# A change to a kernel

A Trainium2 kernel in raw Bass. Each change is traced through the code before it is run; then its result is given, and at the end why.

## The inputs

The reference program's inputs, by name, type and shape:

~~~text
x: float32 [2, 512, 128]
ctx_1024: float32 [2, 32, 128]
mask_BxS2_bf1: bool [2, 32]
g_xattn: float32 [1]
g_ffn: float32 [1]
L0_xattn_ln_x_g: float32 [128]
L0_xattn_ln_x_b: float32 [128]
L0_xattn_ln_l_g: float32 [128]
L0_xattn_ln_l_b: float32 [128]
L0_xattn_qn_g: float32 [64]
L0_xattn_kn_g: float32 [64]
L0_xattn_Wq: float32 [128, 1024]
L0_xattn_Wkv: float32 [128, 2048]
L0_xattn_Wout: float32 [1024, 128]
L0_xattn_bout: float32 [128]
L0_ffn_kernel_router_DE: float32 [128, 8]
L0_ffn_kernel_gating_EDF: float32 [8, 128, 256]
L0_ffn_kernel_up_EDF: float32 [8, 128, 256]
L0_ffn_kernel_down_EFD: float32 [8, 256, 128]
~~~

## The kernel

This version passes the check below. Parts that the changes do not touch are left out, as marked.

~~~python
from contextlib import ExitStack
import concourse.bass as bass
from concourse import mybir
P = 128
F32 = mybir.dt.float32
F32R = mybir.dt.float32r
F16 = mybir.dt.float16
BF16 = mybir.dt.bfloat16
U8 = mybir.dt.uint8
ALU = mybir.AluOpType
ACT = mybir.ActivationFunctionType
AX_X = mybir.AxisListType.X
# ... lines 13 to 16 left out
def flamingo_gated_block(nc, x, ctx_in, mask, g_xattn, g_ffn, ln_x_g, ln_x_b, ln_l_g, ln_l_b, qn_g, kn_g,
                         Wq, Wkv, Wout, bout, router, w_gate, w_up, w_down, out):
    B, N, D = x.shape
    C = ctx_in.shape[1]
    DH = qn_g.shape[0]
    INNER = Wq.shape[1]
    H = INNER // DH
    HG = 4
    NG = H // HG
    GC = HG * DH
    QT = N // P
    T = B * QT
# ... lines 29 to 35 left out
    E, _, F = w_gate.shape
    FC = F // P
    W3 = 3 * GC
    with ExitStack() as ctx:
        def sb(name, shape, dt):
            return ctx.enter_context(nc.sbuf_tensor(name, shape, dt))
        def ps(name, shape, dt):
            return ctx.enter_context(nc.psum_tensor(name, shape, dt))
        def sem(name):
            return ctx.enter_context(nc.semaphore(name))
        scores = [ps(f"scores{k}", [P, 1024], F32) for k in range(2)]
        turned = ps("turned", [P, 512], F32)
        attn_o = ps("attn_o", [P, 512], F32)
        proj_qk = ps("proj_qk", [P, 512], F32)
        proj_v = ps("proj_v", [P, 512], F32)
        x_sb = sb("x_sb", [P, T, D], F32)
        ctx_sb = sb("ctx_sb", [B * C, D], F32)
# ... lines 53 to 55 left out
        bout_b = sb("bout_b", [P, D], F32)
        gates = sb("gates", [P, 2], F32)
        gates_t = sb("gates_t", [P, 2], F32)
        mask_u8 = sb("mask_u8", [1, B * C], U8)
        mask_row = sb("mask_row", [1, B * C], BF16)
        ones_row = sb("ones_row", [1, P], BF16)
        ident = sb("ident", [P, P], F32)
# ... lines 63 to 73 stand in the diff
        stats = sb("stats", [P, T + 1, 6], F32)
        moments = sb("moments", [P, T + 1, 2], F32)
        ln_v = sb("ln_v", [P, 8, QT], F32)
        ln_l = sb("ln_l", [P, 8, QT], F32)
        ln_e = sb("ln_e", [P, 8, QT], F32)
        ln_t = sb("ln_t", [P, 8, 3, QT], F32)
# ... lines 80 to 89 stand in the diff
        rms_l = sb("rms_l", [P, 2, 8], F32)
        rms_e = sb("rms_e", [P, 2, 8], F32)
# ... lines 92 to 95 left out
        v_ctx = [sb(f"v_ctx{k}", [C, HG, 2, DH], F16) for k in range(B)]
        q_st = [sb(f"q_st{k}", [P, HG, N], F16) for k in range(B)]
# ... lines 98 to 107 left out
        probs_c = [sb(f"probs_c{k}", [P, HG * C], F32) for k in range(2)]
# ... lines 109 to 111 left out
        o_sb = sb("o_sb", [P, T * INNER], F32)
        oT = [q_st[k][:, :, :].rearrange("p h n -> p (h n)").bitcast(F32) for k in range(2)]
        spare = [probs[k][:, :, :].rearrange("p h n -> p (h n)") for k in range(2)]
# ... lines 115 to 129 stand in the diff
        x_in, ctx_inn, gains_in = sem("x_in"), sem("ctx_inn"), sem("gains_in")
        x_in2 = sem("x_in2")
        w0_in, w_in, rest_in, moe_in = sem("w0_in"), sem("w_in"), sem("rest_in"), sem("moe_in")
# ... lines 133 to 141 stand in the diff
                                                        ("rms_step", "norm_ok", "gain_ok", "qkhi_ok", "qklo_ok"))
        qkT_ok, qkst_ok, v_mm, vhi_ok, vlo_ok = (sem(n) for n in ("qkT_ok", "qkst_ok", "v_mm", "vhi_ok", "vlo_ok"))
        ksw_ok, vbd_ok = sem("ksw_ok"), sem("vbd_ok")
        s_ok, max_ok, exp_ok, pT_ok, raw_ok, phi_ok, plo_ok, pv_ok = (sem(n) for n in (
            "s_ok", "max_ok", "exp_ok", "pT_ok", "raw_ok", "phi_ok", "plo_ok", "pv_ok"))
# ... lines 147 to 158 stand in the diff
                if per * i + c > 0:
                    eng.wait_ge(s, per * i + c)
            else:
                eng.wait_ge(s, i * per + max(c, 1))
        FIRST = 9
        QK_SLOT = [-7, -4, -1, 2, 5]
        V_SLOT = [2, 5, 8, 11, 14]
        T_SLOT = [s + 7 for s in QK_SLOT]
# ... lines 167 to 173 stand in the diff
        def qk_bank(i, u, t):
            return (scores[1][:, 512:1024], scores[0][:, 0:512], scores[0][:, 512:1024], scores[1][:, 0:512],
                    proj_qk[:, :])[t] if is_first(i, u) else proj_qk[:, :]
        def turn_bank(i, u, t):
            return ((attn_o, turned)[t % 2] if is_first(i, u) else proj_v)[:, :].bitcast(F16)
        def is_item(i, n):
            return not isinstance(i, int) or 0 <= PER * i + n < ITEMS
        def units_at(i, n):
            for u, s in ((n // UNIT + 1, n % UNIT), (n // UNIT + 2, n % UNIT - UNIT)):
                if s >= QK_SLOT[0] and (not isinstance(i, int) or 0 <= B * i + u < UNITS):
                    yield u, s
        def tiles_at(i, n, slots, lag):
            for u, s in units_at(i, n):
                for t, at in enumerate(slots):
# ... lines 188 to 191 left out
        def run_slots(eng, slot):
            for n in range(FIRST_QK[0], FIRST):
                slot(0, n)
            with eng.Fori(0, NG - 1) as i:
                for n in range(FIRST, FIRST + PER):
                    slot(i, n)
            for n in range(FIRST, PER + 8):
                slot(NG - 1, n)
        def rows_cols(t):
            return (C, GC) if t == 0 else (P, 0)
# ... lines 202 to 209 left out
        GP = PER // HG
        CH_B0A, CH_CTX, CH_B0B, CH_B1A, CH_B1B, CH_2A, CH_2B = range(7)
# ... lines 212 to 229 stand in the diff
        OUT_SLOT = [22, 25, 28, 31]
        NORM_SLOT = OUT_SLOT[-1] + 4
        def turned_o(j):
            return proj_v[:, 0:HALF] if j < 2 * QT else scores[j % 4 // 2][:, j % 2 * 512:j % 2 * 512 + HALF]
        def oT_half(j):
            return oT[0 if j < 2 * QT else j // 2 % 2][:, j % 2 * HALF:(j % 2 + 1) * HALF]
        def y_bank(t):
            return (proj_qk if t < QT or t % 2 == 0 else proj_v)[:, 0:D]
        def out_step(i, n, lag):
            return [t for t in range(QT) if isinstance(i, int) and i == NG - 1 and n == OUT_SLOT[t] + lag]
# ... lines 240 to 246 stand in the diff
            x_v = x.rearrange("b (t p) d -> p (b t) d", p=P)
            sp.dma_start(x_sb[:, 0:QT, :], x_v[:, 0:QT, :]).then_inc(x_in, 16)
            wq_v = Wq.rearrange("d (g c) -> d g c", g=NG)
            wkv_v = Wkv.rearrange("d (k g c) -> d k g c", k=2, g=NG)
            w_v = wqkv[:, :].rearrange("p (g k c) -> p g k c", g=NG, k=3)
            for k, g in enumerate((ln_l_g, ln_l_b, ln_x_g, ln_x_b)):
                sp.dma_start(gains[:, k:k + 1], g.unsqueeze(1)).then_inc(gains_in, 16)
            sp.dma_start(w_v[:, 0, 0, :], wq_v[:, 0, :]).then_inc(w0_in, 16)
            sp.dma_start(w_v[:, 0, 1:3, :], wkv_v[:, :, 0, :]).then_inc(w0_in, 16)
            sp.dma_start(x_sb[:, QT:T, :], x_v[:, QT:T, :]).then_inc(x_in2, 16)
# ... lines 257 to 259 left out
            sp.dma_start(w_v[:, 1:NG, 0, :], wq_v[:, 1:NG, :]).then_inc(w_in, 16)
            sp.dma_start(w_v[:, 1:NG, 1, :], wkv_v[:, 0, 1:NG, :]).then_inc(w_in, 16)
            sp.dma_start(w_v[:, 1:NG, 2, :], wkv_v[:, 1, 1:NG, :]).then_inc(w_in, 16)
            sp.dma_start(bout_b[:, :], bout.partition_broadcast(P)).then_inc(rest_in, 16)
            sp.dma_start(wr[:, :], router).then_inc(rest_in, 16)
            sp.dma_start(wout[:, :, :], Wout.rearrange("(c p) d -> p c d", p=P)).then_inc(rest_in, 16)
            sp.dma_start(wg[:, :].rearrange("p (e f) -> p e f", e=E), w_gate.rearrange("e d f -> d e f")).then_inc(moe_in, 16)
            sp.dma_start(wu[:, :].rearrange("p (e f) -> p e f", e=E), w_up.rearrange("e d f -> d e f")).then_inc(moe_in, 16)
            sp.dma_start(wd[:, :].rearrange("p (e c d) -> p e c d", e=E, c=FC),
                         w_down.rearrange("e (c p) d -> p e c d", p=P)).then_inc(moe_in, 16)
            def slot(i, n):
                for u, t, tau in tiles_at(i, n, V_SLOT, 1):
                    if t == 0:
                        if isinstance(i, int):
                            need(sp, vlo_ok, i, TP, tau + 1)
                        else:
                            need(sp, o_ok, i, GP, QT * (u - 1))
                        for h in range(HG):
                            sp.dma_start(
                                v_bd[u % B][C * h:C * (h + 1), :, DH * h:DH * (h + 1)],
                                v_ctx[u % B][:, h, :, :]).then_inc(vbd_ok, 16)
                for u, t, tau in tiles_at(i, n, T_SLOT, 1):
                    if t == TILES - 1:
                        need(sp, qkst_ok, i, TP, tau + 1)
                        sp.dma_start(k_sw[u % B][0:DH, :, :], k_st[u % B][DH:P, :, :]).then_inc(ksw_ok, 16)
                        sp.dma_start(k_sw[u % B][DH:P, :, :], k_st[u % B][0:DH, :, :]).then_inc(ksw_ok, 16)
            sp.wait_ge(const_ok, 1)
            run_slots(sp, slot)
            out_v = out.rearrange("b (t p) d -> p (b t) d", p=P)
            for half in range(B):
                sp.wait_ge(y_ok, (E - 1) * B * QT + (half + 1) * QT)
                sp.dma_start(out_v[:, half * QT:(half + 1) * QT, :], x1[:, half * QT:(half + 1) * QT, :]).then_inc(out_ok, 16)
            sp.wait_ge(out_ok, 16 * B)
        @block.gpsimd
        def _(pool):
            nc.gpsimd.memset(ident[:, :], 0.0).then_inc(const_z, 1)
            nc.gpsimd.memset(ones_row[:, :], 1.0)
            for e in range(E):
                nc.gpsimd.memset(falling[:, e:e + 1], float(E - e))
# ... lines 299 to 321 stand in the diff
                        q = qk[tau % 2][:, 0:GC].rearrange("p (h d) -> p h d", d=DH)
                        nc.gpsimd.tensor_tensor(q, q, head_gain[:, :].unsqueeze(1).broadcast_to([P, HG, DH]),
                                                ALU.mult).then_inc(gain_ok, 1)
                for u, t, tau in [x for lag in (4, 5) for x in tiles_at(i, n, QK_SLOT, lag)
                                  if is_first(i, x[0]) == (lag == 4)]:
                    rows, c0 = rows_cols(t)
                    need(pool, qkhi_ok, i, TP, tau + 1)
                    hl = qk_hl[tau % 2]
                    nc.gpsimd.tensor_tensor(
                        hl[0:rows, c0 // DH:8, 1, :], qk[tau % 2][0:rows, c0:512].rearrange("p (h d) -> p h d", d=DH),
                        hl[0:rows, c0 // DH:8, 0, :], ALU.subtract).then_inc(qklo_ok, 1)
                for k, is_ctx in steps_of(i, n - 3):
                    w = P if is_ctx else 512
                    need(pool, phi_ok, i, KP, k + 1)
                    need(pool, pv_ok, i, KP, k + 1 - SPLIT)
# ... lines 337 to 352 stand in the diff
            act.dma_start(gates[:, 1:2], g_ffn.partition_broadcast(P)).then_inc(gates_in, 16)
            act.dma_start(ctx_sb[:, :], ctx_in.rearrange("b c d -> (b c) d")).then_inc(ctx_inn, 16)
            nc.scalar.preload_act_table_set("exp_and_others")
            act.wait_ge(gates_in, 32)
            nc.scalar.activation(gates_t[:, :], gates[:, :], ACT.Tanh).then_inc(gate_ok, 1)
            nc.scalar.preload_act_table_set("natural_log_exp_and_others")
            def rsqrt_start(c):
                r, n = CHAIN_ROWS[c], CHAIN_COLS[c]
                act.wait_ge(var_ok, c + 1)
# ... lines 362 to 373 stand in the diff
            def with_gain(k, bank, cols, g):
                act.wait_ge(zT_ok, k + 1)
                w = cols.stop - cols.start
                nc.scalar.activation(lnT[:, cols], bank[:, 0:w], ACT.Identity, scale=gains[:, g:g + 1],
                                     bias=gains[:, g + 1:g + 2]).then_inc(lnT_ok, 1)
            with_gain(0, turned, slice(B * N, B * N + B * C), 2)
            with_gain(1, proj_qk, slice(0, N), 0)
            rsqrt_start(CH_B1B)
            def evacuate(j):
# ... lines 383 to 386 left out
                nc.scalar.copy(oT_half(j), turned_o(j)).then_inc(oTa_ok, 1)
# ... lines 388 to 405 stand in the diff
                nc.scalar.copy(p_raw[k % RAW][:, 0:w], turned[:, 0:w]).then_inc(raw_ok, 1)
            def slot(i, n):
# ... lines 408 to 415 stand in the diff
                    g = m // HG
# ... lines 417 to 419 left out
                    nc.scalar.activation(probs[g % 2][:, m % HG, :], scores[m % 2][:, 0:KEYS], ACT.Exp,
# ... lines 421 to 453 left out
                for u, t, tau in tiles_at(i, n, T_SLOT, 1):
# ... lines 455 to 457 left out
                    if t == 0:
                        nc.scalar.copy(k_st[u % B][:, :, N:KEYS],
                                       tr[:, 512:1024].rearrange("p (h c) -> p h c", c=P)[:, :, 0:C]).then_inc(qkst_ok, 1)
                    else:
                        cols = slice((t - 1) * P, t * P)
                        nc.scalar.copy(q_st[u % B][:, :, cols], tr[:, 0:512].rearrange("p (h c) -> p h c", c=P))
                        nc.scalar.copy(k_st[u % B][:, :, cols],
# ... lines 465 to 469 left out
                        evacuate(2 * t + h)
# ... lines 471 to 478 stand in the diff
                    second_rows(0)
# ... lines 480 to 498 stand in the diff
                nc.vector.bn_stats(stats[0:rows, k, :], src).then_inc(bn_ok, 1)
            def norm_moments(k, rows, done):
                dve.wait_ge(bn_ok, done)
# ... lines 502 to 507 left out
            def rsqrt_finish(c):
# ... lines 509 to 512 left out
                link(nc.vector.tensor_tensor(a[0], e, e, ALU.mult))
                link(nc.vector.tensor_tensor(a[1], a[0], v, ALU.mult))
                link(nc.vector.tensor_scalar(a[2], a[1], -0.5, 1.5, ALU.mult, ALU.add))
                link(nc.vector.tensor_tensor(ln_r[0:r, c, 0:n], a[2], e, ALU.mult))
            def first_norm(b, c):
                tiles = range(b * QT, (b + 1) * QT)
                dve.wait_ge(x_in if b == 0 else x_in2, 16)
                done = bn[0]
# ... lines 521 to 523 left out
                for k, t in enumerate(tiles):
                    last = norm_moments(t, P, done + k + 1)
                link(last)
                nc.vector.tensor_scalar(ln_v[:, c, :], moments[:, b * QT:(b + 1) * QT, 1], LN_EPS, None,
                                        ALU.add).then_inc(var_ok, 1)
            def second_norm(b, c1, c2):
                var = moments[:, b * QT:(b + 1) * QT, 1]
                link(nc.vector.tensor_tensor(ln_t[:, c2, 0, :], ln_r[:, c1, :], ln_r[:, c1, :], ALU.mult))
                link(nc.vector.tensor_tensor(ln_t[:, c2, 1, :], ln_t[:, c2, 0, :], var, ALU.mult))
                nc.vector.tensor_scalar(ln_v[:, c2, :], ln_t[:, c2, 1, :], LN_EPS, None, ALU.add).then_inc(var_ok, 1)
            def normalise(b, c1, c2):
                link(nc.vector.tensor_tensor(ln_s[:, b * QT:(b + 1) * QT], ln_r[:, c1, :], ln_r[:, c2, :], ALU.mult))
# ... lines 536 to 547 stand in the diff
            norm_stats(T, B * C, ctx_sb[:, :])
            bn[0] += 1
            link(norm_moments(T, B * C, bn[0]))
            nc.vector.tensor_scalar(ln_v[0:B * C, CH_CTX, 0:1], moments[0:B * C, T, 1:2], LN_EPS, None,
                                    ALU.add).then_inc(var_ok, 1)
# ... lines 553 to 555 left out
            nc.vector.tensor_scalar(z[0:B * C, T, :], ctx_sb[:, :], moments[0:B * C, T, 0:1], ln_r[0:B * C, CH_CTX, 0:1],
                                    ALU.subtract, ALU.mult).then_inc(z_ok, 1)
# ... lines 558 to 565 left out
            nc.vector.scalar_tensor_tensor(out=head_gain[:, :], in0=head_gains[:, 0, :], scalar=DH ** -0.5,
# ... lines 567 to 574 stand in the diff
                dve.wait_ge(y_mm, 2 * t + 2)
                link(nc.vector.tensor_tensor(x1_t[:, t % 2, :], y_bank(t), bout_b[:, :], ALU.add))
                nc.vector.scalar_tensor_tensor(out=x1[:, t, :], in0=x1_t[:, t % 2, :], scalar=gates_t[:, 0:1],
                                               in1=x_sb[:, t, :], op0=ALU.mult, op1=ALU.add).then_inc(x1_ok, 1)
                dve.wait_ge(x1_ok, t + 1)
                norm_stats(t, P, x1[:, t, :])
                bn[0] += 1
                link(norm_moments(t, P, bn[0]))
                if t % QT == QT - 1:
                    b = t // QT
                    nc.vector.tensor_scalar(ln_v[:, CH_2A + b, :], moments[:, b * QT:(b + 1) * QT, 1], LN_EPS, None,
                                            ALU.add).then_inc(var_ok, 1)
            def second_z(b):
                for t in range(b * QT, (b + 1) * QT):
# ... lines 589 to 599 stand in the diff
                ins.then_inc(rt_step, 1)
                dve.wait_ge(rt_step, rstep[0])
            def route(b, phase):
                tok = slice(b * QT, (b + 1) * QT)
                fall = falling[:, :].unsqueeze(1).broadcast_to([P, QT, E])
                def r(k):
                    return rt[:, k, tok, :]
                def v(k):
                    return rs[:, k, tok]
                def over(k):
# ... lines 610 to 617 stand in the diff
                    dve.wait_ge(rt_exp, 2 * b + 1)
                    rlink(nc.vector.tensor_reduce(v(1), r(1), AX_X, ALU.add))
                    rlink(nc.vector.reciprocal(v(2), v(1)))
                    rlink(nc.vector.tensor_tensor(r(4), r(1), over(2), ALU.mult))
                if phase in (1, 2):
                    second = phase - 1
                    prob, a, best, pos = r(8 if second else 4), 5 + 4 * second, 6 if second else 3, 7 if second else 0
                    rlink(nc.vector.tensor_reduce(v(best), prob, AX_X, ALU.max))
                    rlink(nc.vector.tensor_tensor(r(a), prob, over(best), ALU.is_ge))
                    rlink(nc.vector.tensor_tensor(r(a + 1), r(a), fall, ALU.mult))
                    rlink(nc.vector.tensor_reduce(v(pos), r(a + 1), AX_X, ALU.max))
                    rlink(nc.vector.tensor_tensor(r(a + 2), r(a + 1), over(pos), ALU.is_equal))
                    if second:
                        nc.vector.tensor_tensor(v(4), v(6), v(3), ALU.subtract).then_inc(rt_exp_in, 1)
                    else:
                        rlink(nc.vector.scalar_tensor_tensor(out=r(8), in0=r(7), scalar=-2.0, in1=prob, op0=ALU.mult,
                                                             op1=ALU.add))
                if phase == 3:
# ... lines 636 to 642 left out
                    nc.vector.tensor_tensor(w_tok[:, tok, :], r(13), r(14), ALU.add).then_inc(w_ok, 1)
                    dve.wait_ge(w_ok, b + 1)
            def newton_step(i, n, k):
                for u, t, tau in tiles_at(i, n, QK_SLOT, 2):
# ... lines 647 to 650 left out
                    if k == 0:
                        need(dve, re_ok, i, TP, tau + 1)
                        nc.vector.tensor_tensor(a[0], e, meansq[0:rows, tau % 2, h0:8], ALU.mult).then_inc(rms_step, 1)
                    elif k == 1:
                        need(dve, rms_step, i, 3 * TP, 3 * tau + 1)
                        nc.vector.scalar_tensor_tensor(out=a[1], in0=a[0], scalar=-0.5, in1=e, op0=ALU.mult,
                                                       op1=ALU.mult).then_inc(rms_step, 1)
                    else:
                        need(dve, rms_step, i, 3 * TP, 3 * tau + 2)
# ... lines 660 to 667 stand in the diff
                    need(dve, den_ok, i, 2 * GP, 2 * g + 2)
                    if g % QT == QT - 1 and (not isinstance(i, int) or B * i + g // QT + 2 < UNITS):
# ... lines 670 to 672 left out
                    o = o_sb[:, bass.ds(i * GC + (t * INNER + (u // B) * GC), GC)].rearrange("p (h d) -> p h d", d=DH)
                    nc.vector.tensor_tensor(o, attn_o[:, 0:GC].rearrange("p (h d) -> p h d", d=DH),
                                            inv_sums[:, g % 2, :].unsqueeze(2).broadcast_to([P, HG, DH]),
                                            ALU.mult).then_inc(o_ok, 1)
                if is_item(i, n):
                    need(dve, s_ok, i, PER, n + 1)
                    need(dve, exp_ok, i, PER, n + 1 - NM)
                    nc.vector.tensor_reduce(neg_max[:, n % NM:n % NM + 1], scores[n % 2][:, 0:KEYS], AX_X, ALU.max,
# ... lines 681 to 687 left out
                if n % HG == 1 and is_item(i, n - 2):
# ... lines 689 to 691 left out
                    nc.vector.tensor_copy(probs_c[g % 2][:, :].rearrange("p (h c) -> p h c", c=C),
                                          probs[g % 2][:, :, N:KEYS]).then_inc(pack_ok, 1)
                if n % HG == 2 and is_item(i, n - 3):
                    g = (n - 3) // HG
                    need(dve, exp_ok, i, PER, n - 2)
                    nc.vector.tensor_scalar(sums_s[:, g % 2, :], sums[:, g % SUMS, :], V_SCALE, None,
                                            ALU.mult).then_inc(den_ok, 1)
                newton_step(i, n, 1)
                for u, t, tau in tiles_at(i, n, V_SLOT, 0):
# ... lines 701 to 707 left out
                    nc.vector.scalar_tensor_tensor(out=lo, in0=p, scalar=V_SCALE, in1=hi, op0=ALU.mult,
                                                   op1=ALU.subtract).then_inc(vlo_ok, 1)
# ... lines 710 to 715 left out
                for u, t, tau in tiles_at(i, n, QK_SLOT, 2):
# ... lines 717 to 719 left out
                    nc.vector.tensor_tensor(qk[tau % 2][0:rows, c0:512].rearrange("p (h d) -> p h d", d=DH),
                                            qk_bank(i, u, t)[0:rows, c0:512].rearrange("p (h d) -> p h d", d=DH),
                                            rms_r[0:rows, tau % 2, c0 // DH:8].unsqueeze(2).broadcast_to(
                                                [rows, 8 - c0 // DH, DH]), ALU.mult).then_inc(norm_ok, 1)
# ... lines 724 to 732 left out
                for u, t, tau in tiles_at(i, n, QK_SLOT, 1):
# ... lines 734 to 737 left out
                    nc.vector.tensor_reduce(sumsq[0:rows, tau % 2, h0:8],
                                            squares[tau % 2][0:rows, c0:512].rearrange("p (h d) -> p h d", d=DH),
                                            AX_X, ALU.add).then_inc(ss_ok, 1)
                    need(dve, ss_ok, i, TP, tau + 1)
                    nc.vector.tensor_scalar(meansq[0:rows, tau % 2, h0:8], sumsq[0:rows, tau % 2, h0:8], 1.0 / DH,
                                            RMS_EPS ** 2, ALU.mult, ALU.max).then_inc(ms_ok, 1)
                if last_slots(i, n, 2):
                    rsqrt_finish(CH_2A)
                    second_z(0)
# ... lines 747 to 795 stand in the diff
            pe.wait_ge(z_ok, 1)
            nc.tensor.transpose(turned[:, 0:B * C], z[0:B * C, T, :], ident[0:B * C, 0:B * C]).then_inc(zT_ok, 1)
            def turn_rows(b, bank):
                for t in range(QT):
                    pe.wait_ge(z_ok, 1 + b * QT + t + 1)
                    last = nc.tensor.transpose(bank[:, t * P:(t + 1) * P], z[:, b * QT + t, :], ident[:, :])
                last.then_inc(zT_ok, 1)
# ... lines 803 to 815 stand in the diff
                v, (_, kind, t) = (u, jobs[k - 1]) if k else (u - 1, jobs[-1])
                need(pe, (vlo_ok, qkst_ok)[kind], i, TP, TILES * v + t + 1)
            def times_values(i, k, cols, o, vh, vl, wait, start, stop):
# ... lines 819 to 821 left out
                nc.tensor.matmul(o, hi[:, cols], vh, start=start, stop=False, skip_group_check=True)
                nc.tensor.matmul(o, hi[:, cols], vl, start=False, stop=False, skip_group_check=True)
                if wait:
                    need(pe, plo_ok, i, KP, k + 1)
                return nc.tensor.matmul(o, lo[:, cols], vh, start=False, stop=stop, skip_group_check=True)
            def turn_o(j):
                t = j // 2
                if j == 0:
                    pe.wait_ge(o_ok, NG * T - QT)
# ... lines 831 to 834 left out
                elif j == 2 * QT:
                    pe.wait_ge(o_ok, NG * T)
# ... lines 837 to 843 left out
            def project_o(j):
                t, h = j // 2, j % 2
                pe.wait_ge(oTa_ok, j + 1)
                if j == 0:
                    pe.wait_ge(rest_in, 16 * 3)
                    pe.wait_ge(norm_ok, TILES * UNITS)
                elif h == 0:
# ... lines 851 to 855 left out
            def turn_rows2(b):
                pe.wait_ge(raw_ok, NG * KP)
                for t in range(QT):
                    pe.wait_ge(z2_ok, b * QT + t + 1)
# ... lines 860 to 875 stand in the diff
                    turn_rows(1, turned)
                if (n - 5) % HG == 0 and is_item(i, n - 6):
# ... lines 878 to 880 left out
                    times_values(i, KSTEPS * ((n - 5) // HG) - 1, slice(0, P), attn_o[:, 0:GC], v_bd[u % B][:, 0, :],
                                 v_bd[u % B][:, 1, :], True, False, True).then_inc(pv_ok, 1)
                if is_item(i, n):
# ... lines 884 to 890 left out
                    s = scores[n % 2]
# ... lines 892 to 897 left out
                for u, t, tau in tiles_at(i, n, V_SLOT, 0):
                    if not is_first(i, u):
                        proj_v_free(i, u, (V_SLOT[t], 0, t))
                    elif t:
                        need(pe, vlo_ok, i, TP, tau)
                    project(i, u, t, proj_v[:, 0:GC], 2 * GC, GC).then_inc(v_mm, 1)
                if (n - 2) % HG == 0 and is_item(i, n - 3):
# ... lines 905 to 907 left out
                    nc.tensor.transpose(turned[:, 0:P], probs_c[g % 2][:, :], ident[:, :]).then_inc(pT_ok, 1)
                if is_item(i, n - 2):
# ... lines 910 to 913 left out
                    for c in range(QT):
                        last = nc.tensor.transpose(turned[:, c * P:(c + 1) * P],
# ... lines 916 to 926 stand in the diff
                    project(i, u, t, qk_bank(i, u, t)[:, c0:512], c0, 2 * GC - c0).then_inc(qk_mm, 1)
                for u, t, tau in tiles_at(i, n, T_SLOT, 0):
                    if not is_first(i, u):
                        proj_v_free(i, u, (T_SLOT[t], 1, t))
                    elif t == 1:
                        pe.wait_ge(lnT_ok, 3)
                    elif t > 1:
# ... lines 934 to 945 left out
                if is_item(i, n - 5):
# ... lines 947 to 953 left out
                    for c in range(QT):
                        vh, vl = (v_hl[u % B][:, part, c, h * DH:(h + 1) * DH] for part in range(2))
                        last = times_values(i, k, slice(c * P, (c + 1) * P), attn_o[:, h * DH:(h + 1) * DH], vh, vl,
                                            c == 0, h == 0 and c == 0, False)
                    last.then_inc(pv_ok, 1)
            run_slots(pe, slot)
# ... lines 960 to 962 left out
            for t in range(QT, T):
                if t + 1 < T:
# ... lines 965 to 967 left out
                    project_o(2 * t + h)
# ... lines 969 to 1009 stand in the diff
        'L0_ffn_kernel_down_EFD']
_OUTS = [((2, 512, 128), 'float32')]
def kernel(**inputs):
# ... lines 1013 to 1022 left out
    for k, (shape, dtype) in enumerate(_OUTS):
# ... lines 1024 to 1029 left out
~~~

## The check

Each version is built for the chip and then run in the instruction-level simulator with its race detector on. The run must end, and the outputs must be finite and agree with the reference within bounds. A version can fail by a data race, a semaphore race, a deadlock, NaN or inf, wrong values, a read of memory that it has not written, or a refusal by the build. The simulator fills memory that was never written with NaN and refuses most reads of bytes that still belong to an earlier tile. The race detector takes semaphore waits and drains, with what follows from them, as order. Queue order serves between TensorE's matmuls and transposes, except in the row-tile case below; on another engine it does not order a compute instruction's write after an earlier compute instruction's read, whatever the distance. It also counts as data races, when nothing orders them, two engines on one PSUM bank and 32-partition quadrant, reads included; two matmuls from different row tiles of one tiling mode into one bank and quadrant; and two Pool instructions in which different Q7 cores both read or both write the same 16 partitions, the cores being counted from each operand's start partition. A wait on an engine's compute instruction covers its earlier compute instructions. Most reads of SBUF or PSUM bytes last written under another tensor's name are refused, padding included.

## Change 1, to the kernel above

~~~diff
--- before.py
+++ after.py
@@ -63,11 +63,8 @@
         ident_h = sb("ident_h", [P, P], F16)
         falling = sb("falling", [P, E], F32)
         wqkv = sb("wqkv", [P, NG * W3], F32)
-        wqkv_hi = sb("wqkv_hi", [P, NG * W3], F32R)
-        wqkv_lo = sb("wqkv_lo", [P, NG * W3], F32R)
         wout = sb("wout", [P, H // 2, D], F32)
         wr = sb("wr", [P, E], F32)
-        wr_hl = sb("wr_hl", [P, 2, E], F32R)
         wg = sb("wg", [P, E * F], F32)
         wu = sb("wu", [P, E * F], F32)
         wd = sb("wd", [P, E * FC * D], F32)
@@ -80,10 +77,8 @@
         ln_r = sb("ln_r", [P, 8, QT], F32)
         ln_s = sb("ln_s", [P, T], F32)
         z = sb("z", [P, T + 1, D], F32)
-        lnT = sb("lnT", [P, B * N + B * C], F32)
         LNW = B * N + (B - 1) * C + P
-        lnT_hi = sb("lnT_hi", [P, LNW], F32R)
-        lnT_lo = sb("lnT_lo", [P, LNW], F32R)
+        lnT = sb("lnT", [P, LNW], F32)
         squares = [sb(f"squares{k}", [P, 512], F32) for k in range(2)]
         sumsq = sb("sumsq", [P, 2, 8], F32)
         meansq = sb("meansq", [P, 2, 8], F32)
@@ -115,15 +110,11 @@
         x1 = v_hl[0][:, :, :, :].rearrange("p k t c -> p (k t c)").bitcast(F32).rearrange("p (t d) -> p t d", t=T)
         x1_t = k_sw[0][:, :, :].rearrange("p h n -> p (h n)").bitcast(F32)[:, 0:2 * D].rearrange(
             "p (t d) -> p t d", t=2)
-        x2T_hi = lnT_hi
-        x2T_lo = lnT_lo
         x2T = lnT
         rt = k_st[0][:, :, :].rearrange("p h n -> p (h n)").bitcast(F32)[:, 0:16 * T * E].rearrange(
             "p (s t e) -> p s t e", s=16, t=T)
         rs = sb("rs", [P, 8, T], F32)
         w_tok = sb("w_tok", [P, T, E], F32)
-        wgu_hi = [wqkv_hi[:, 2 * F * k:2 * F * (k + 1)] for k in range(2)]
-        wgu_lo = [wqkv_lo[:, 2 * F * k:2 * F * (k + 1)] for k in range(2)]
         th = [p_raw[k] for k in range(2)]
         gt = [p_raw[2 + k] for k in range(2)]
         hid = [spare[1][:, 512 * k:512 * (k + 1)] for k in range(2)]
@@ -133,9 +124,8 @@
         const_z, const_ok, ident_h_ok = sem("const_z"), sem("const_ok"), sem("ident_h_ok")
         mask_ok, mask_f = sem("mask_ok"), sem("mask_f")
         head_gain_ok = sem("head_gain_ok")
-        whi_ok, wlo_ok = sem("whi_ok"), sem("wlo_ok")
         bn_ok, var_ok, lnl_ok, lne_ok, newton = sem("bn_ok"), sem("var_ok"), sem("lnl_ok"), sem("lne_ok"), sem("newton")
-        z_ok, zT_ok, lnT_ok, lnhi_ok, lnlo_ok = sem("z_ok"), sem("zT_ok"), sem("lnT_ok"), sem("lnhi_ok"), sem("lnlo_ok")
+        z_ok, zT_ok, lnT_ok = sem("z_ok"), sem("zT_ok"), sem("lnT_ok")
         qk_mm, sq_ok, ss_ok, ms_ok, rl_ok, re_ok = (sem(n) for n in
                                                    ("qk_mm", "sq_ok", "ss_ok", "ms_ok", "rl_ok", "re_ok"))
         rms_step, norm_ok, gain_ok, qkhi_ok, qklo_ok = (sem(n) for n in
@@ -147,12 +137,11 @@
         pack_ok, den_ok, o_ok = sem("pack_ok"), sem("den_ok"), sem("o_ok")
         oT_mm, oTa_ok, y_mm, x1_ok = (sem(n) for n in ("oT_mm", "oTa_ok", "y_mm", "x1_ok"))
         gates_in = sem("gates_in")
-        gate_ok, wr_ok = sem("gate_ok"), sem("wr_ok")
-        z2_ok, z2T_ok, x2T_ok, x2hi_ok, x2lo_ok, logit_ok = (sem(n) for n in (
-            "z2_ok", "z2T_ok", "x2T_ok", "x2hi_ok", "x2lo_ok", "logit_ok"))
+        gate_ok = sem("gate_ok")
+        z2_ok, z2T_ok, x2T_ok, logit_ok = (sem(n) for n in ("z2_ok", "z2T_ok", "x2T_ok", "logit_ok"))
         rt_step, rt_exp_in, rt_exp, w_ok = sem("rt_step"), sem("rt_exp_in"), sem("rt_exp"), sem("w_ok")
-        wsp_hi, wsp_lo, g_mm, u_mm, th_ok, gt_ok, hid_ok, d_mm, y_ok = (sem(n) for n in (
-            "wsp_hi", "wsp_lo", "g_mm", "u_mm", "th_ok", "gt_ok", "hid_ok", "d_mm", "y_ok"))
+        g_mm, u_mm, th_ok, gt_ok, hid_ok, d_mm, y_ok = (sem(n) for n in (
+            "g_mm", "u_mm", "th_ok", "gt_ok", "hid_ok", "d_mm", "y_ok"))
         out_ok = sem("out_ok")
         def need(eng, s, i, per, c):
             if isinstance(i, int):
@@ -167,7 +156,6 @@
         FIRST_QK = [s - UNIT + 3 for s in range(TILES)]
         first_shift = {id(QK_SLOT): FIRST_QK, id(T_SLOT): [s + 5 for s in FIRST_QK],
                        id(V_SLOT): [s + 7 for s in FIRST_QK]}
-        WEIGHTS = [-6, -5, -4]
         BATCH1 = -8
         def is_first(i, u):
             return isinstance(i, int) and B * i + u == 0
@@ -212,18 +200,12 @@
         CHAIN_ROWS = [P, B * C, P, P, P, P, P]
         CHAIN_COLS = [QT, 1, QT, QT, QT, QT, QT]
         XPER = 2 * B * FC
-        XFIRST = 6
         XSLOTS = E * B * FC
-        def is_slot(i, n):
-            return not isinstance(i, int) or 0 <= XPER * i + n < XSLOTS
-        def run_expert_slots(eng, slot):
-            for n in range(-2, XFIRST):
-                slot(0, n)
-            with eng.Fori(0, E // 2 - 1) as i:
-                for n in range(XFIRST, XFIRST + XPER):
-                    slot(i, n)
-            for n in range(XFIRST, XPER + 4):
-                slot(E // 2 - 1, n)
+        def is_slot(n):
+            return 0 <= n < XSLOTS
+        def run_expert_slots(slot):
+            for n in range(-2, XSLOTS + 4):
+                slot(n)
         def expert_of(n):
             return n // 4, (n % 4) // FC, n % FC
         HALF = INNER // 2
@@ -240,7 +222,7 @@
         def last_slots(i, n, k):
             return isinstance(i, int) and i == NG - 1 and n == NORM_SLOT + k
         def logits(b):
-            return (turned, proj_v)[b][:, 0:QT * 2 * E]
+            return (turned, proj_v)[b][:, 0:QT * E]
         block = ctx.enter_context(nc.Block())
         @block.sync
         def _(sp):
@@ -299,23 +281,14 @@
             pool.wait_ge(const_z, 1)
             nc.gpsimd.affine_select(out=ident[:, :], in_=ident[:, :], compare_op=ALU.not_equal, fill=1.0, base=0,
                                     pattern=[[-1, P]], channel_multiplier=1).then_inc(ident_h_ok, 1)
-            for part in (lnT_hi, lnT_lo):
-                nc.gpsimd.memset(part[:, B * (N + C):LNW].bitcast(F32), 0.0)
+            nc.gpsimd.memset(lnT[:, B * (N + C):LNW], 0.0)
             for k in range(2):
                 nc.gpsimd.memset(qk_hl[k][:, :, :, :], 0.0)
             for k in range(B):
                 last = nc.gpsimd.memset(v_bd[k][:, :, :], 0.0)
             last.then_inc(const_ok, 1)
-            def weights_lo(g):
-                pool.wait_ge(whi_ok, g + 1)
-                cols = slice(g * W3, (g + 1) * W3)
-                nc.gpsimd.tensor_tensor(wqkv_lo[:, cols], wqkv[:, cols], wqkv_hi[:, cols].bitcast(F32),
-                                        ALU.subtract).then_inc(wlo_ok, 1)
-            weights_lo(0)
             pool.wait_ge(head_gain_ok, 1)
             def slot(i, n):
-                if isinstance(i, int) and i == 0 and n - 5 in WEIGHTS:
-                    weights_lo(1 + WEIGHTS.index(n - 5))
                 for u, t, tau in tiles_at(i, n, QK_SLOT, 3):
                     if t:
                         need(pool, norm_ok, i, TP, tau + 1)
@@ -337,16 +310,6 @@
                     nc.gpsimd.tensor_tensor(p_lo[k % SPLIT][:, 0:w], p_raw[k % RAW][:, 0:w], p_hi[k % SPLIT][:, 0:w],
                                             ALU.subtract).then_inc(plo_ok, 1)
             run_slots(pool, slot)
-            def expert_slot(i, n):
-                e, half, c = expert_of(n + 2)
-                if (n + 2) % 4 == 0 and is_slot(i, n + 2):
-                    need(pool, wsp_hi, i, 4, 2 * e + 2)
-                    need(pool, u_mm, i, XPER, 4 * (e - 1))
-                    for k, w in enumerate((wg, wu)):
-                        nc.gpsimd.tensor_tensor(wgu_lo[e % 2][:, k * F:(k + 1) * F], w[:, bass.ds(i * (2 * F) + e * F, F)],
-                                                wgu_hi[e % 2][:, k * F:(k + 1) * F].bitcast(F32),
-                                                ALU.subtract).then_inc(wsp_lo, 1)
-            run_expert_slots(pool, expert_slot)
         @block.scalar
         def _(act):
             act.dma_start(gates[:, 0:1], g_xattn.partition_broadcast(P)).then_inc(gates_in, 16)
@@ -362,12 +325,8 @@
                 nc.scalar.activation(ln_l[0:r, c, 0:n], ln_v[0:r, c, 0:n], ACT.Ln).then_inc(lnl_ok, 1)
                 act.wait_ge(lnl_ok, c + 1)
                 nc.scalar.activation(ln_e[0:r, c, 0:n], ln_l[0:r, c, 0:n], ACT.Exp, scale=-0.5).then_inc(lne_ok, 1)
-            def weights_hi(g):
-                act.wait_ge(w0_in if g == 0 else w_in, 32 if g == 0 else 48)
-                nc.scalar.copy(wqkv_hi[:, g * W3:(g + 1) * W3], wqkv[:, g * W3:(g + 1) * W3]).then_inc(whi_ok, 1)
             rsqrt_start(CH_B0A)
             rsqrt_start(CH_CTX)
-            weights_hi(0)
             rsqrt_start(CH_B0B)
             rsqrt_start(CH_B1A)
             act.wait_ge(gains_in, 16 * 7)
@@ -388,18 +347,11 @@
             def second_rows(b):
                 act.wait_ge(z2T_ok, b + 1)
                 nc.scalar.copy(x2T[:, b * N:(b + 1) * N], (turned, attn_o)[b][:, :]).then_inc(x2T_ok, 1)
-                act.wait_ge(x2T_ok, b + 1)
-                nc.scalar.copy(x2T_hi[:, b * N:(b + 1) * N], x2T[:, b * N:(b + 1) * N]).then_inc(x2hi_ok, 1)
             def route_exp(b, k):
                 tok = slice(b * QT, (b + 1) * QT)
                 act.wait_ge(rt_exp_in, 2 * b + k + 1)
                 o, a = (rs[:, 5, tok], rs[:, 4, tok]) if k else (rt[:, 1, tok, :], rt[:, 0, tok, :])
                 nc.scalar.activation(o, a, ACT.Exp).then_inc(rt_exp, 1)
-            def expert_weights_hi(i, e):
-                need(act, u_mm, i, XPER, 4 * (e - 1))
-                for k, w in enumerate((wg, wu)):
-                    nc.scalar.copy(wgu_hi[e % 2][:, k * F:(k + 1) * F],
-                                   w[:, bass.ds(i * (2 * F) + e * F, F)]).then_inc(wsp_hi, 1)
             def raw(i, k, w):
                 need(act, pT_ok, i, KP, k + 1)
                 need(act, plo_ok, i, KP, k + 1 - RAW)
@@ -408,8 +360,6 @@
                 if isinstance(i, int) and i == 0:
                     if n == BATCH1:
                         with_gain(2, turned, slice(N, B * N), 0)
-                    if n in WEIGHTS:
-                        weights_hi(1 + WEIGHTS.index(n))
                 rms = list(tiles_at(i, n, QK_SLOT, 2))
                 m = n - 1
                 if is_item(i, m):
@@ -471,8 +421,6 @@
                 if last_slots(i, n, 0):
                     rsqrt_start(CH_2A)
             run_slots(act, slot)
-            act.wait_ge(moe_in, 48)
-            expert_weights_hi(0, 0)
             for j in range(2 * QT, 2 * T):
                 evacuate(j)
                 if j == 2 * QT + 1:
@@ -480,19 +428,16 @@
                 if j == 2 * QT + 5:
                     route_exp(0, 0)
             rsqrt_start(CH_2B)
-            def expert_slot(i, n):
-                e, half, c = expert_of(n + 2)
-                if (n + 2) % 4 == 0 and is_slot(i, n + 2) and n != -2:
-                    expert_weights_hi(i, e)
-                if is_slot(i, n):
-                    need(act, g_mm, i, XPER, n + 1)
-                    need(act, gt_ok, i, XPER, n - 1)
+            def expert_slot(n):
+                if is_slot(n):
+                    need(act, g_mm, 0, 0, n + 1)
+                    need(act, gt_ok, 0, 0, n - 1)
                     nc.scalar.activation(th[n % 2][:, :], scores[n % 2][:, 0:512], ACT.Tanh, scale=0.5).then_inc(th_ok, 1)
-                if isinstance(i, int) and i == 0 and n == 0:
+                if n == 0:
                     second_rows(1)
-                if isinstance(i, int) and i == 0 and n in (1, 3, 5):
+                if n in (1, 3, 5):
                     route_exp((n - 1) // 2 if n < 5 else 1, (1, 0, 1)[n // 2])
-            run_expert_slots(act, expert_slot)
+            run_expert_slots(expert_slot)
         @block.vector
         def _(dve):
             def norm_stats(k, rows, src):
@@ -536,12 +481,6 @@
                 for t in range(b * QT, (b + 1) * QT):
                     nc.vector.tensor_scalar(z[:, t, :], x_sb[:, t, :], moments[:, t, 0:1], ln_s[:, t:t + 1],
                                             ALU.subtract, ALU.mult).then_inc(z_ok, 1)
-            def split_ln(k, cols):
-                dve.wait_ge(lnT_ok, k + 1)
-                nc.vector.tensor_copy(lnT_hi[:, cols], lnT[:, cols]).then_inc(lnhi_ok, 1)
-                dve.wait_ge(lnhi_ok, k + 1)
-                nc.vector.tensor_tensor(lnT_lo[:, cols], lnT[:, cols], lnT_hi[:, cols].bitcast(F32),
-                                        ALU.subtract).then_inc(lnlo_ok, 1)
             bn = [0]
             first_norm(0, CH_B0A)
             dve.wait_ge(ctx_inn, 16)
@@ -567,8 +506,6 @@
                                            in1=head_gains[:, 1, :], op0=ALU.mult, op1=ALU.mult).then_inc(head_gain_ok, 1)
             nc.vector.tensor_scalar(mask_row[:, :], mask_u8[:, :], 1.0, MASKED, ALU.subtract, ALU.mult).then_inc(mask_ok, 1)
             dve.wait_ge(const_ok, 1)
-            split_ln(0, slice(B * N, B * N + B * C))
-            split_ln(1, slice(0, N))
             rsqrt_finish(CH_B1B)
             normalise(1, CH_B1A, CH_B1B)
             def residual(t):
@@ -589,11 +526,6 @@
                     nc.vector.tensor_scalar(z[:, t, :], x1[:, t, :], moments[:, t, 0:1],
                                             ln_r[:, CH_2A + b, t % QT:t % QT + 1], ALU.subtract,
                                             ALU.mult).then_inc(z2_ok, 1)
-            def second_lo(b):
-                cols = slice(b * N, (b + 1) * N)
-                dve.wait_ge(x2hi_ok, b + 1)
-                nc.vector.tensor_tensor(x2T_lo[:, cols], x2T[:, cols], x2T_hi[:, cols].bitcast(F32),
-                                        ALU.subtract).then_inc(x2lo_ok, 1)
             rstep = [0]
             def rlink(ins):
                 rstep[0] += 1
@@ -610,8 +542,7 @@
                     return v(k).unsqueeze(2).broadcast_to([P, QT, E])
                 if phase == 0:
                     dve.wait_ge(logit_ok, QT * (b + 1))
-                    rlink(nc.vector.tensor_reduce(r(3), logits(b).rearrange("p (t k e) -> p t e k", t=QT, k=2), AX_X,
-                                                  ALU.add))
+                    rlink(nc.vector.tensor_copy(r(3), logits(b).rearrange("p (t e) -> p t e", t=QT)))
                     rlink(nc.vector.tensor_reduce(v(0), r(3), AX_X, ALU.max))
                     nc.vector.tensor_tensor(r(0), r(3), over(0), ALU.subtract).then_inc(rt_exp_in, 1)
                 if phase == 1:
@@ -660,8 +591,6 @@
                         nc.vector.scalar_tensor_tensor(out=rms_r[0:rows, tau % 2, h0:8], in0=a[1], scalar=1.5, in1=e,
                                                        op0=ALU.add, op1=ALU.mult).then_inc(rms_step, 1)
             def slot(i, n):
-                if isinstance(i, int) and n == BATCH1:
-                    split_ln(2, slice(N, B * N))
                 if n % HG == 1 and is_item(i, n - 9):
                     g = (n - 9) // HG
                     need(dve, pv_ok, i, KP, KSTEPS * (g + 1))
@@ -747,49 +676,42 @@
                 for t in out_step(i, n, 0):
                     if t == 0:
                         dve.wait_ge(rest_in, 16 * 3)
-                        nc.vector.tensor_copy(wr_hl[:, 0, :], wr[:, :]).then_inc(wr_ok, 1)
-                        dve.wait_ge(wr_ok, 1)
-                        nc.vector.tensor_tensor(wr_hl[:, 1, :], wr[:, :], wr_hl[:, 0, :].bitcast(F32),
-                                                ALU.subtract).then_inc(wr_ok, 1)
                         dve.wait_ge(gate_ok, 1)
                 for t in out_step(i, n, 3):
                     residual(t)
             run_slots(dve, slot)
-            second_lo(0)
             for t in range(QT, T):
                 residual(t)
                 if t < QT + 2:
                     route(0, t - QT)
             rsqrt_finish(CH_2B)
             second_z(1)
-            def expert_slot(i, n):
-                if is_slot(i, n):
-                    need(dve, th_ok, i, XPER, n + 1)
-                    need(dve, hid_ok, i, XPER, n - 1)
+            def expert_slot(n):
+                if is_slot(n):
+                    need(dve, th_ok, 0, 0, n + 1)
+                    need(dve, hid_ok, 0, 0, n - 1)
                     nc.vector.scalar_tensor_tensor(out=gt[n % 2][:, :], in0=th[n % 2][:, :], scalar=1.0,
                                                    in1=scores[n % 2][:, 0:512], op0=ALU.add,
                                                    op1=ALU.mult).then_inc(gt_ok, 1)
-                    need(dve, gt_ok, i, XPER, n + 1)
-                    need(dve, u_mm, i, XPER, n + 1)
-                    need(dve, d_mm, i, XPER, n - 1)
+                    need(dve, gt_ok, 0, 0, n + 1)
+                    need(dve, u_mm, 0, 0, n + 1)
+                    need(dve, d_mm, 0, 0, n - 1)
                     nc.vector.tensor_tensor(hid[n % 2][:, :], gt[n % 2][:, :], scores[n % 2][:, 512:1024],
                                             ALU.mult).then_inc(hid_ok, 1)
-                if isinstance(i, int) and i == 0 and 0 <= n <= 5:
-                    if n == 0:
-                        second_lo(1)
+                if 0 <= n <= 5:
                     route((0, 0, 1, 1, 1, 1)[n], (2, 3, 0, 1, 2, 3)[n])
                 m = n - 2
-                if is_slot(i, m) and m % FC == FC - 1:
+                if is_slot(m) and m % FC == FC - 1:
                     e, half, _ = expert_of(m)
-                    need(dve, d_mm, i, XPER, m + 1)
+                    need(dve, d_mm, 0, 0, m + 1)
                     for k in range(QT):
                         t = half * QT + k
-                        need(dve, y_ok, i, 2 * T, T * (e - 1) + t + 1)
+                        need(dve, y_ok, 0, 0, T * (e - 1) + t + 1)
                         nc.vector.scalar_tensor_tensor(
                             out=x1[:, t, :], in0=(turned, attn_o)[half][:, k * D:(k + 1) * D],
-                            scalar=w_tok[:, t, bass.ds(i * 2 + e, 1)], in1=x1[:, t, :], op0=ALU.mult,
+                            scalar=w_tok[:, t, e:e + 1], in1=x1[:, t, :], op0=ALU.mult,
                             op1=ALU.add).then_inc(y_ok, 1)
-            run_expert_slots(dve, expert_slot)
+            run_expert_slots(expert_slot)
         @block.tensor
         def _(pe):
             pe.wait_ge(ident_h_ok, 1)
@@ -803,13 +725,12 @@
             turn_rows(0, proj_qk)
             pe.wait_ge(ident_h_ok, 2)
             pe.wait_ge(mask_ok, 1)
+            pe.wait_ge(const_ok, 1)
             def project(i, u, t, out_ap, c0, cols):
                 first = B * N + (u % B) * C if t == 0 else (u % B) * N + (t - 1) * P
                 toks = slice(first, first + P)
                 w = bass.ds(i * W3 + ((u // B) * W3 + c0), cols)
-                nc.tensor.matmul(out_ap, lnT_hi[:, toks], wqkv_hi[:, w], start=True, stop=False)
-                nc.tensor.matmul(out_ap, lnT_hi[:, toks], wqkv_lo[:, w], start=False, stop=False)
-                return nc.tensor.matmul(out_ap, lnT_lo[:, toks], wqkv_hi[:, w], start=False, stop=True)
+                return nc.tensor.matmul(out_ap, lnT[:, toks], wqkv[:, w], start=True, stop=True)
             def proj_v_free(i, u, s):
                 jobs = sorted([(a, 0, t) for t, a in enumerate(V_SLOT)] + [(a, 1, t) for t, a in enumerate(T_SLOT)])
                 k = jobs.index(s)
@@ -860,16 +781,14 @@
                     last = nc.tensor.transpose((turned, attn_o)[b][:, t * P:(t + 1) * P], z[:, b * QT + t, :], ident[:, :])
                 last.then_inc(z2T_ok, 1)
             def router_logits(b):
-                pe.wait_ge(x2lo_ok, b + 1)
-                pe.wait_ge(wr_ok, 2)
+                pe.wait_ge(x2T_ok, b + 1)
+                pe.wait_ge(rest_in, 16 * 3)
                 if b:
                     pe.wait_ge(x1_ok, T)
-                r = wr_hl[:, :, :].rearrange("p k e -> p (k e)")
                 for t in range(QT):
-                    o = logits(b)[:, t * 2 * E:(t + 1) * 2 * E]
+                    o = logits(b)[:, t * E:(t + 1) * E]
                     toks = slice((b * QT + t) * P, (b * QT + t + 1) * P)
-                    nc.tensor.matmul(o, x2T_hi[:, toks], r, start=True, stop=False)
-                    nc.tensor.matmul(o, x2T_lo[:, toks], r, start=False, stop=True).then_inc(logit_ok, 1)
+                    nc.tensor.matmul(o, x2T[:, toks], wr[:, :], start=True, stop=True).then_inc(logit_ok, 1)
             def slot(i, n):
                 if isinstance(i, int) and n == BATCH1:
                     pe.wait_ge(lnT_ok, 1)
@@ -916,11 +835,13 @@
                                                    probs[(m // HG) % 2][:, m % HG, c * P:(c + 1) * P], ident[:, :])
                     last.then_inc(pT_ok, 1)
                 for u, t, tau in tiles_at(i, n, QK_SLOT, 0):
-                    need(pe, wlo_ok, i, 1, u // B + 1)
                     if isinstance(i, int) and i == 0 and u < B:
-                        pe.wait_ge(lnlo_ok, (2 if u == 0 else 3) if t else 1)
+                        pe.wait_ge(w0_in, 32)
+                        pe.wait_ge(lnT_ok, (2 if u == 0 else 3) if t else 1)
                         if u == 0 and t == TILES - 1:
                             pe.wait_ge(lnT_ok, 2)
+                    elif not isinstance(i, int) or u // B:
+                        pe.wait_ge(w_in, 48)
                     if not is_first(i, u):
                         need(pe, norm_ok, i, TP, tau)
                     _, c0 = rows_cols(t)
@@ -969,41 +890,36 @@
                 if t == QT:
                     router_logits(0)
             pe.wait_ge(moe_in, 48)
-            def expert_slot(i, n):
-                if isinstance(i, int) and i == 0 and n == 2:
+            def expert_slot(n):
+                if n == 2:
                     router_logits(1)
-                if is_slot(i, n):
+                if is_slot(n):
                     e, half, c = expert_of(n)
                     toks = slice(half * N, (half + 1) * N)
-                    if n % 4 == 0:
-                        need(pe, wsp_lo, i, 4, 2 * e + 2)
-                    if isinstance(i, int) and i == 0 and n < 4:
-                        pe.wait_ge(x2lo_ok, half + 1)
-                    need(pe, hid_ok, i, XPER, n - 1)
-                    for k, done in enumerate((g_mm, u_mm)):
-                        o = scores[n % 2][:, k * 512:(k + 1) * 512]
-                        w = slice(k * F + c * P, k * F + (c + 1) * P)
-                        nc.tensor.matmul(o, wgu_hi[e % 2][:, w], x2T_hi[:, toks], start=True, stop=False)
-                        nc.tensor.matmul(o, wgu_hi[e % 2][:, w], x2T_lo[:, toks], start=False, stop=False)
-                        nc.tensor.matmul(o, wgu_lo[e % 2][:, w], x2T_hi[:, toks], start=False,
+                    if n < 4:
+                        pe.wait_ge(x2T_ok, half + 1)
+                    need(pe, hid_ok, 0, 0, n - 1)
+                    for k, (w, done) in enumerate(((wg, g_mm), (wu, u_mm))):
+                        nc.tensor.matmul(scores[n % 2][:, k * 512:(k + 1) * 512],
+                                         w[:, e * F + c * P:e * F + (c + 1) * P], x2T[:, toks], start=True,
                                          stop=True).then_inc(done, 1)
-                if isinstance(i, int) and i == 0 and n == 1:
+                if n == 1:
                     turn_rows2(1)
                 m = n - 1
-                if is_slot(i, m):
+                if is_slot(m):
                     e, half, c = expert_of(m)
-                    need(pe, hid_ok, i, XPER, m + 1)
+                    need(pe, hid_ok, 0, 0, m + 1)
                     if c == 0:
-                        need(pe, y_ok, i, 2 * T, T * (e - 1) + (half + 1) * QT)
-                        if isinstance(i, int) and i == 0 and m < 4:
+                        need(pe, y_ok, 0, 0, T * (e - 1) + (half + 1) * QT)
+                        if m < 4:
                             pe.wait_ge(rt_step, 1)
                     for k in range(QT):
                         last = nc.tensor.matmul((turned, attn_o)[half][:, k * D:(k + 1) * D],
                                                 hid[m % 2][:, k * P:(k + 1) * P],
-                                                wd[:, bass.ds(i * (2 * FC * D) + (e * FC + c) * D, D)],
+                                                wd[:, (e * FC + c) * D:(e * FC + c + 1) * D],
                                                 start=(c == 0 and k == 0), stop=(c == FC - 1), skip_group_check=True)
                     last.then_inc(d_mm, 1)
-            run_expert_slots(pe, expert_slot)
+            run_expert_slots(expert_slot)
 _INS = ['x', 'ctx_1024', 'mask_BxS2_bf1', 'g_xattn', 'g_ffn', 'L0_xattn_ln_x_g', 'L0_xattn_ln_x_b', 'L0_xattn_ln_l_g',
         'L0_xattn_ln_l_b', 'L0_xattn_qn_g', 'L0_xattn_kn_g', 'L0_xattn_Wq', 'L0_xattn_Wkv', 'L0_xattn_Wout',
         'L0_xattn_bout', 'L0_ffn_kernel_router_DE', 'L0_ffn_kernel_gating_EDF', 'L0_ffn_kernel_up_EDF',
~~~

### Trace

1. Inventory, in diff order.
- SBUF: `wqkv_hi`, `wqkv_lo`, `wr_hl`, `lnT_hi`, `lnT_lo` go. `lnT` grows to `LNW` columns. Aliases `x2T_hi/lo` and `wgu_hi/lo` go.
- Semaphores: `whi_ok, wlo_ok, lnhi_ok, lnlo_ok, wr_ok, x2hi_ok, x2lo_ok, wsp_hi, wsp_lo` go.
- `WEIGHTS`, `XFIRST` go. Expert slots become a Python loop; `is_slot(n)` loses `i`.
- `logits(b)` shrinks to `QT*E` columns.
- Pool: the memset targets `lnT` padding; `weights_lo` and its expert slot go.
- ACT: `weights_hi`, the `x2T_hi` copy, `expert_weights_hi`, and a `moe_in` wait go.
- DVE: `split_ln`, `second_lo`, and the `wr_hl` pair go; phase 0 uses `tensor_copy`; static indices replace `bass.ds`.
- PE: `const_ok` wait added; single fp32 matmuls in `project`, the router and gate/up; waits moved to `w0_in`, `w_in`, `lnT_ok`, `x2T_ok`, `rest_in`.

2. Shapes. x is (2,512,128), so QT=4, T=8. `ctx_1024` is (2,32,128), so C=32. `qk_bank[:, c0:512]` with width `2*GC-c0` gives GC=256, DH=64, W3=768. Removed `WEIGHTS` covered groups 1 to 3, so NG=4. `n % 4 // FC` with two halves gives FC=2, F=256.

3. Is every `lnT` column written? LNW = 1024+32+128 = 1184. ACT `with_gain` writes 1024:1088, 0:512, 512:1024. Pool memsets 1088:1184. A context tile reads 1024:1152 (u=0) or 1056:1184 (u=1). All columns are written under the name `lnT`, so no NaN enters.

4. Is the padding ordered before PE? `pe.wait_ge(const_ok, 1)` precedes every `project`. The increment rides the last `v_bd` memset, and a wait covers earlier Pool instructions. Pool reaches it after only `const_z`, so the wait cannot block in a cycle. The ACT writes lie in disjoint columns.

5. `lnT` waits at QK. For i=0, u=0: t=0 waits 1, t=1..4 wait 2. u=1: t=0 waits 1, t>0 waits 3. u=1, t=0 reads only context columns. V jobs for a unit come after its QK jobs. For unit 1, t=1 stands at n=-4; `with_gain(2)` runs in ACT at n=-8, needing `zT_ok` 3 from PE's `turn_rows(1, turned)` at n=-8. That in turn needs `normalise(1)`, which DVE now reaches sooner. The chain closes without a loop.

6. Weights. Prologue QK jobs are u=0 and u=1, group 0: `w0_in` 32 from two DMAs, a full count. The first Fori slot n=9 holds u=2, s=-7: `not isinstance(i, int)` gives `w_in` 48, three DMAs. V jobs of u=1 at n=11 and 14 read group i; for i=0 `w0_in` was passed, and for i>=1 `w_in` was. u=2's V is at n=18, after n=9. In the tail, i=3 follows those waits. Each DMA is read only after its full semaphore count.

7. PSUM at the first unit. `proj_qk` holds the transposed rows that `with_gain(1)` reads, and t=4 writes it only after `lnT_ok` 2. The turn bank `turned` keeps its `lnT_ok` 3 wait. Removing DVE's splits frees no reader of PSUM, since they touched SBUF only.

8. Does `second_rows(0)` overwrite `lnT[:, 0:512]` while PE still projects? Its wait is `z2T_ok` 1, incremented by a PE transpose in `turn_rows2`. The last projects are at n<=14 of i=3 (u=1 V), while the output slots start at 22. The PE increment covers earlier PE instructions, hence those reads. Half 1 is later still.

9. Operand legality. `project` takes F32 stationary [128,128] and F32 moving with up to 512 columns; the tensor engine page allows 512 for all dtypes. Output fits a bank. The gate/up output is 512 fp32 in one bank, with `scores` halves being separate banks. F32 matmul with a register offset was already used for `wd`. Both operands have the same dtype.

10. Router. `wr` is one of three `rest_in` DMAs (bout, router, Wout); PE waits 48. `x2T_ok` b+1 stands behind the ACT copy. Four matmuls, each start=True, land in disjoint columns of `turned`. Does a later start damage earlier logits? The Trainium skill's PSUM page says `first_mm` clears bits, not data, and none accumulates again. The copy view `(t e)` is [P,4,E], matching `r(3)`; only one PSUM input.

11. Who frees the router banks? `turned`: the copy increments `rt_step`, and PE's first down matmul (m=0) waits `rt_step` 1. ACT had read `turned` before `x2T_ok` 1, which the router awaited. `attn_o`: ACT's `second_rows(1)` read is covered by `x2T_ok` 2 in `router_logits(1)` at n=2; the first half-1 down matmul is m=2 at n=3. `proj_v` is guarded by `x1_ok` T.

12. Expert slots by hand. n=0: PE waits `x2T_ok` 1, increments g_mm and u_mm to 1; ACT th 1, then `second_rows(1)` waits `z2T_ok` 2. PE n=1 issues its matmuls (half 0), then `turn_rows2(1)`, releasing ACT; then m=0 awaits `hid_ok` 1, which DVE gives in n=0 before `route(0,2)`. n=2: router(1), half-1 matmuls, then m=1. DVE n=2 waits `u_mm` 3 and `logit_ok` 8, both available. DVE n=3 phase 1 waits `rt_exp` 3 from ACT n=3, whose th needs g_mm 4; PE n=3 needs only `hid_ok` 2. No cycle.

13. Middle and last. n=9: PE waits `hid_ok` 8, ACT `gt_ok` 8, DVE `hid_ok` 8 and `d_mm` 8, each protecting the buffer of n-2. With `need(..., 0, 0, c)` the int branch yields `c` when positive. Last n=XSLOTS+3; the last combine is m=XSLOTS-1, at n=XSLOTS+1. `y_ok` ends at E*8, so the output waits are reachable. `w_tok[:, t, e:e+1]` with absolute e equals the former `i*2+e`. The first half-1 combine is at n=5, after `route(1,3)` in the same slot and its `w_ok` wait.

14. Did removed waits protect reuse? `th` on `p_raw` waits `g_mm`, and PE had passed `plo_ok` for every step, so Pool's reads are done. `gt` follows `th_ok`. `hid` on `probs[1]` follows `u_mm`, behind PE's transposes. `rt` over `k_st[0]` is first written after `logit_ok`. PE's turn and tail lines 960 to 967 are partly left out, yet `second_rows(0)` keeps its place. `wg` and `wu` are now read by PE directly, behind `pe.wait_ge(moe_in, 48)`.

15. Weighing. No broken order, unwritten byte or illegal operand appears; numerics move from split float32r to plain fp32, with no lost term. Space shrinks. The riskiest new access is PE reading `lnT` beyond column 1088 and its later overwrite; `pe.wait_ge(const_ok, 1)` and the `z2T_ok` wait close them. The forecast is a pass, with the remaining doubt in left-out lines.

Verdict before the run: it passes the check (chance of passing: 91 in 100).

### Result

The version passed the check. It also gave the right result on a Trainium2 chip.

## Why change 1 passed

A near version failed with a data race:

~~~text
RaceCondition: Single-core race (core 0)
READ(lnT) without proper synchronization with prior op WRITE(lnT) which is Pool instruction #17, but this READ is only synchronized with Pool instructions through #16.
Prior Instruction I-145 :  PL Memset out=[dt.float32@lnT_set+1088:[[1184, 128], [1, 96]]] mode=Const constant=0 
Current Instruction I-3761 :  PE Matmult wait:S[lnT_ok]>=1 out=[dt.float32@scores1_set+768:[[1024, 128], [1, 256]]] in=[dt.float32@wqkv_set+256:[[3072, 128], [1, 256]], dt.float32@lnT_set+1024:[[1184, 128], [1, 128]]] start_tensor_calc=True stop_tensor_calc=True tile_size=(128, 128) tile_position=(0, 0)  update:S[qk_mm]++1
~~~

From that version to this one:

~~~diff
--- before.py
+++ after.py
@@ -726,4 +726,5 @@
             pe.wait_ge(ident_h_ok, 2)
             pe.wait_ge(mask_ok, 1)
+            pe.wait_ge(const_ok, 1)
             def project(i, u, t, out_ap, c0, cols):
                 first = B * N + (u % B) * C if t == 0 else (u % B) * N + (t - 1) * P
~~~

The fragile place is the 96-column padding of `lnT`. Pool zeroes 1088:1184, and PE's first context projection reads 1024:1152, so columns 1088:1152 pass directly from Pool to PE.

In the kernel before the change, PE's `lnlo_ok` wait followed DVE's `split_ln`, which stood after `dve.wait_ge(const_ok, 1)`; that chain ordered the padding memsets. The change removes it. The new `lnT_ok` wait covers ACT's writes. DVE's `mask_ok` increment stands before its `const_ok` wait, so it does not help either. The added `pe.wait_ge(const_ok, 1)` does: its increment is on the last `v_bd` memset, later on Pool, and by the check's rule covers the earlier ones.

The near version lacks exactly that line. Its message names the Pool memset I-145 (`lnT_set+1088`, 96 columns, Pool #17) and the PE matmul I-3761 (`lnT_set+1024`, 128 columns), ordered only through Pool #16. That is likely the `affine_select` behind `ident_h_ok`.

The deciding rule, from the check and the message, is that a read on another engine needs a wait reaching the write. The overview skill page also says that engines run in parallel and synchronise only through semaphores.

The trace in hindsight. The forecast was right. Step 4 decided it, with the columns from step 3: the `const_ok` wait covers the padding memset. It did not say that the removed `lnlo_ok` chain had carried this order, and step 14, on removed waits, omits it too.

Step 5 is false in "u=1, t=0 reads only context columns": the read is 1056:1184, of which 1088:1184 is 96 columns of padding. Step 3 had the range right, and step 4's wait closes it. Its sentence "V jobs for a unit come after its QK jobs" is also false for a whole unit: from unit 1 on, V t=0 stands at slot 2 and QK t=4 at slot 5. It holds tile by tile, nine slots apart, and that is enough for the waits on `lnT`.

The expert-slot waits in steps 12 and 13 recount correctly. The pass settles the doubt about left-out PE lines named in steps 14 and 15, for this version.

To carry over. When a change removes an intermediate copy and lets PE read the source buffer directly, list every engine that writes any column read, padding included, and check that PE's remaining waits reach each writer that the removed chain used to cover.
